# A change to a kernel

A Trainium2 kernel in Tile for eight cores. Each change is traced through the code before it is run; then its result is given, and at the end why.

## The inputs

From the reference program:

~~~python
kernel_name = 'mk_recurrent_d1_jaxref_r4_88aa77'
~~~

The reference program's inputs, by name, type and shape, before any split over the cores:

~~~text
L0_attn_x_bld: bfloat16 [4, 1024, 256]
L0_attn_Wq: bfloat16 [256, 16, 64]
L0_attn_Wkv_down: bfloat16 [256, 64]
L0_attn_Wk_up: bfloat16 [64, 16, 64]
L0_attn_Wv_up: bfloat16 [64, 16, 64]
L0_attn_Wout: bfloat16 [16, 64, 256]
L0_ffn_wqkv: bfloat16 [2, 256, 1536]
L0_ffn_q_scale: bfloat16 [2, 64]
L0_ffn_k_scale: bfloat16 [2, 64]
L0_ffn_wo: bfloat16 [2, 512, 256]
L0_ffn_ln_g: bfloat16 [2, 256]
L0_ffn_ln_b: bfloat16 [2, 256]
L0_ffn_w1: bfloat16 [2, 256, 1364]
L0_ffn_b1: bfloat16 [2, 1364]
L0_ffn_w2: bfloat16 [2, 682, 256]
L0_ffn_b2: bfloat16 [2, 256]
~~~

## The kernel

This version passes the check below. Parts that the changes do not touch are left out, as marked.

~~~python
import contextlib
import numpy as np
import ml_dtypes
import concourse.bass as bass
import concourse.tile as tile
from concourse import mybir
BF = mybir.dt.bfloat16
F32 = mybir.dt.float32
AF = mybir.ActivationFunctionType
ALU = mybir.AluOpType
AX = mybir.AxisListType
PSUM = bass.MemoryType.PSUM
G8 = [list(range(8))]
# ... lines 14 to 21 left out
def _tables():
    p = np.arange(640) - 128.0
    half = np.arange(0, 64, 2, dtype=np.float64)
    inv = 1.0 / 10000.0 ** (half / 64)
    fr = p[:, None] * inv[None]
    base = (half + 0.4 * 64) / (1.4 * 64)
    sc = base[None] ** ((p - 192.0) / 64.0)[:, None]
    c, s = np.cos(fr), np.sin(fr)
    def pack(cq, ck):
        t = np.stack([cq, ck], 1)
        return t.reshape(5, 128, 128).transpose(1, 0, 2).copy()
    C = pack(8 * np.concatenate([c * sc, c * sc], -1), np.concatenate([c / sc, c / sc], -1))
    S = pack(8 * np.concatenate([-s * sc, s * sc], -1), np.concatenate([-s / sc, s / sc], -1))
# ... lines 35 to 41 stand in the diff
        self.eng = {}
        self.slots = {k: [0.0] * n for k, n in slots.items()}
        self.events = {}
        self.tasks = []
        self.session = False
        self.names, self.log = [], []
    def add(self, gen, prio, t=0.0):
        k = [gen, prio, t, None, len(self.names), 0, None]
        self.names.append(gen.__name__)
        self.log.append([])
        self.tasks.append(k)
        k[3] = next(gen)
    def start_of(self, k):
        r = k[3]
        t = 0.0
        for e in r["need"]:
# ... lines 58 to 60 left out
        for tag, n in r["al"].items():
# ... lines 62 to 67 left out
        t0 = {e: max(t, k[2] + (0.05 if e == k[6] else 0.2), self.eng.get(e, 0.0)) for e, _ in r["eng"]}
        return min((t0[e] + c, t0[e], c, e) for e, c in r["eng"])[1:]
    def rank(self, k):
        r = RANK[k[4]] if self.ranked else []
        return r[k[5]] - k[1] if k[5] < len(r) else -k[1]
    def run(self):
        while self.tasks:
# ... lines 75 to 79 left out
            _, (t, cost, eng), k = best
            r = k[3]
            self.log[k[4]].append(r)
            k[5] += 1
            for tag, n in r["al"].items():
# ... lines 85 to 89 left out
            try:
                k[3] = k[0].send(eng)
            except StopIteration:
                self.tasks.remove(k)
            self.eng[eng] = end
            k[2] = end
            k[6] = eng
            for tag, n in r["fr"].items():
                self.slots[tag] += [end + 0.2] * n
            for e, d in r["ev"].items():
# ... lines 100 to 102 left out
def St(eng, cost, need=(), al=None, fr=None, ev=None, ex=False, gl=None):
    engs = [(eng, cost)] if isinstance(eng, str) else list(zip(eng, cost))
    return dict(eng=engs, need=need, al=al or {}, fr=fr or {}, ev=ev or {}, ex=ex, gl=gl)
def kernel(tc, ins, outs):
    nc = tc.nc
    pe, dve, act, pool, sp = nc.tensor, nc.vector, nc.scalar, nc.gpsimd, nc.sync
# ... lines 109 to 120 left out
    half_d = nc.inline_tensor(np.repeat((np.arange(8) % 2).astype(np.float32)[:, None], 128, 1), "c_half")
    def program(safe, badi):
        es = contextlib.ExitStack()
        with es:
            P = es.enter_context(tc.tile_pool(name=f"persist{int(safe)}", bufs=1))
            W = es.enter_context(tc.tile_pool(name=f"work{int(safe)}", bufs=2))
            W1 = es.enter_context(tc.tile_pool(name=f"work1{int(safe)}", bufs=1))
            W3 = es.enter_context(tc.tile_pool(name=f"work3{int(safe)}", bufs=3))
            W6 = es.enter_context(tc.tile_pool(name=f"work6{int(safe)}", bufs=6))
            W4 = es.enter_context(tc.tile_pool(name=f"work4{int(safe)}", bufs=4))
# ... lines 131 to 133 left out
            EXPSET = "natural_log_exp_and_others"
            NOSYNC = mybir.DependencyInfo(mybir.DependencyClass.NoSync, mybir.DependencyReason.DATA)
            actst = {"pre": act.preload_act_table_set(EXPSET), "seg": []}
            def nosync(frm, to):
                if not (safe or MANUAL):
                    tc.add_manual_dep(frm.ins, to.ins.name, NOSYNC, reason="act tables")
# ... lines 140 to 147 left out
            def mmtile(shape, dt=F32):
                return PMM.tile(shape, dt, name="mm", tag="mm")
            xin = ins["L0_attn_x_bld"]
            x_own = P.tile([128, 4, 256], BF, name="x_own")
# ... lines 152 to 154 left out
            ident = P.tile([128, 128], BF, name="ident")
# ... lines 156 to 162 left out
            w2 = [P.tile([128, 6, 256], BF, name=f"w2{l}") for l in range(2)]
# ... lines 164 to 199 left out
            sp.dma_start(out=vz[0:4, 0:682], in_=ins["L0_ffn_b1"].rearrange("l (a n) -> (l a) n", a=2))
            sp.dma_start(out=vz[4:6, 0:256], in_=ins["L0_ffn_b2"][:, :])
            sp.dma_start(out=vz[6:8, 0:256], in_=ins["L0_ffn_ln_g"][:, :])
            sp.dma_start(out=vz[8:10, 0:256], in_=ins["L0_ffn_ln_b"][:, :])
# ... lines 204 to 206 left out
            ones1 = P.tile([128, 128], BF, name="ones1")
            dve.memset(ones1[:], 1.0)
# ... lines 209 to 223 left out
            def rview(t, size, i, n):
                return t[:, i:i + 2 * (size + 1)].rearrange("p (c n) -> p c n", c=2)[:, :, :n]
# ... lines 226 to 229 left out
            def ln_rstd(g):
                sl = slice(4 * g, 4 * g + 4)
                rsqrt_act(rst[:, sl], mv[:, sl, 1], lnt[:, sl], bias=epst[:])
            def ln_apply(g, xs):
                for n in range(4):
                    m = 4 * g + n
                    dve.tensor_scalar(xn[:, m, :], xs[:, n, :], mv[:, m, 0:1], rst[:, m:m + 1], op0=ALU.subtract, op1=ALU.mult)
            def ln_T(g, c):
                pt = mmtile([128, 4, 128], BF)
                for k in range(4):
                    pe.transpose(pt[:, k, :], xn[:, 4 * g + k, c * 128:(c + 1) * 128], ident[:])
                return pt[:].rearrange("p a b -> p (a b)")
            own_cols = [Hs[0][:, 128:640], Hs[0][:, HS + 129:HS + 641]]
            ln_stats(0, x_own)
            ln_rstd(0)
            ln_apply(0, x_own)
            for c, f in ((0, act.copy), (1, dve.tensor_copy)):
                f(own_cols[c], ln_T(0, c))
            def a_own():
                for c in range(2):
                    yield St("DVE", 0.25, ev={f"xw{c}": 0})
                    dve.tensor_copy(xpad[:, c, bass.ds(half * 512 + 129, 512)], own_cols[c])
            def a_oth():
                yield St("DVE", 1.9)
# ... lines 254 to 256 left out
                yield St("DVE", 1.1)
                ln_apply(1, x_oth)
                for c in range(2):
                    yield St("PE", 0.45, al={"mm": 1})
                    pt = ln_T(1, c)
                    who = yield St(("ACT", "DVE"), (0.5, 0.35), fr={"mm": 1}, ev={f"xo{c}": 0.3})
                    dst = xpad[:, c, bass.ds((1 - half) * 512 + 129, 512)]
                    (act.copy if who == "ACT" else dve.tensor_copy)(dst, pt)
                yield St("DVE", 0.4, ev={"h0": 0}, need=["xo0", "xo1"])
                v = xpad[:, 0, bass.ds((1 - half) * 512 + 129 + 384, 128)]
                dve.tensor_scalar(Hs[0][:, 0:128], v, hv[:, 0:1], None, op0=ALU.mult)
                v = xpad[:, 1, bass.ds((1 - half) * 512 + 129 + 383, 129)]
                dve.tensor_scalar(Hs[0][:, HS:HS + 129], v, hv[:, 0:1], None, op0=ALU.mult)
            TC = [P.tile([128, 5, 2, 64], BF, name=f"TC{l}") for l in range(2)]
            TS = [P.tile([128, 5, 2, 64], BF, name=f"TS{l}") for l in range(2)]
            def b_tab(l):
                c4 = tcb.rearrange("p w (a d) -> p w a d", a=2)
                s5 = tsb.rearrange("p w (a d) -> p w a d", a=2)
                for w in (4, 3, 2, 1, 0):
                    yield St("Pool", 0.8, ev={f"tab{l}{w}": 0})
                    pool.tensor_tensor(TC[l][:, w], c4[:, w], qk_s[l][:], op=ALU.mult)
                    q5 = qk_s[l][:].rearrange("p a (e d) -> p a e d", e=2)
                    pool.tensor_tensor(
                        TS[l][:, w].rearrange("p a (e d) -> p a e d", e=2),
                        s5[:, w].rearrange("p a (e d) -> p a e d", e=2),
                        q5[:, :, ::-1, :], op=ALU.mult)
            cB = [P.tile([128, 1], F32, name=f"cB{l}") for l in range(2)]
            def shift_from_sq(dst, b2, mul):
                pool.tensor_scalar(dst, b2, 1e-12, None, op0=ALU.max)
                eact(dst, dst, AF.Ln)
                eact(dst, dst, AF.Exp, scale=0.5)
                pool.tensor_scalar(dst, dst, -mul, 78.0, op0=ALU.mult, op1=ALU.add)
# ... lines 289 to 294 stand in the diff
                dve.tensor_tensor(pm[:], s2[:, :, 0:32], s2[:, :, 32:64], op=ALU.max)
                pr2 = W1.tile([128, 32], F32, name="pr2", tag="pr2")
                dve.tensor_tensor(pr2[:], pm[:, 0, :], pm[:, 1, :], op=ALU.mult)
                b2 = W.tile([128, 1], F32, name="b2", tag="b2")
                dve.reduce_max(b2[:], pr2[:], axis=AX.X)
                yield St("ACT", 0.8, ex=True, ev={f"cB{l}": 0.6})
                shift_from_sq(cB[l][:], b2[:], 8.2)
            cols = P.tile([128, 6, 16], F32, name="cols")
            NST = 256
            stats = P.tile([128, NST], F32, name="stats")
            scount = [0]
            def stat_slot(n):
# ... lines 307 to 310 left out
            if safe:
                dve.tensor_scalar(hneg[:], hv[:], 1.0, 1e30, op0=ALU.subtract, op1=ALU.mult)
# ... lines 313 to 327 left out
            yTs = [P.tile([128, 4, 512], BF, name=f"yT{Q}", tag=f"yT{Q}") for Q in range(2)]
            MM = {"mm": 1}
            AD = ("ACT", "DVE")
            def cpy(who, o, i):
                (act.copy if who == "ACT" else dve.tensor_copy)(o, i)
            def a_lat():
                yield St("Pool", 0.6, need=["xo0", "xo1", "xw0", "xw1"])
# ... lines 335 to 337 left out
                pool.tensor_copy(wdd[:], wd[:, :, None, :].to_broadcast([128, 2, 2, 64]))
                for Q in range(2):
                    yield St("PE", 0.5, al=MM)
                    ps = mmtile([128, 512])
                    for c in range(2):
                        pe.matmul(ps[:], wdd[:, c].rearrange("p a d -> p (a d)"), xpad[:, c, 129 + 512 * Q:129 + 512 * (Q + 1)], start=(c == 0), stop=(c == 1))
                    who = yield St(AD, (0.5, 0.6), fr=MM, ev={f"latT{Q}": 0})
                    cpy(who, latT[:, 512 * Q:512 * (Q + 1)], ps[:])
                yield St("Pool", 2.1)
                pool.tensor_tensor(lsq[:], latT[:], latT[:], op=ALU.mult)
                for Q in range(2):
                    yield St("PE", 0.3, al=MM)
                    ps = mmtile([128, 512])
                    pe.matmul(ps[:], ones1[:], lsq[:, 512 * Q:512 * (Q + 1)], start=True, stop=True)
                    yield St("DVE", 0.6, fr=MM)
                    dve.reduce_max(lm2[:, Q:Q + 1], ps[:], axis=AX.X)
                yield St("DVE", 0.1, ev={"lm": 0})
                dve.tensor_tensor(lm[:], lm2[:, 0:1], lm2[:, 1:2], op=ALU.max)
            def a_lat2():
                yield St("PE", 0.8, al=MM, need=["latT0"])
                ps = mmtile([128, 8, 64])
# ... lines 359 to 361 left out
                who = yield St(AD, (0.5, 0.6), fr=MM, ev={"lat": 0})
                cpy(who, lat[:, :, 0:64], ps[:])
            def a_wp():
                for src, BD, ev in ((wk_sb, BDk, "bdk"), (wv_sb, BDv, "bdv")):
                    yield St("PE", 0.3, al=MM, need=["latT0"])
                    pt = mmtile([128, 4, 64], BF)
                    for j in range(4):
                        pe.transpose(pt[:, j, :], src[:, j * 128:(j + 1) * 128], ident[0:64, 0:64])
                    yield St("ACT", 0.6, fr=MM, ev={ev: 0})
                    act.copy(BD[0:64, :, 0:64], pt[0:64, :, :])
                    act.copy(BD[64:128, :, 64:128], pt[64:128, :, :])
                for j2 in range(2):
                    yield St("PE", 0.5, al=MM)
                    pt = mmtile([128, 2, 2, 128], BF)
                    for jj in range(2):
                        for c in range(2):
                            pe.transpose(pt[:, jj, c, :], wq_sb[:, c, (2 * j2 + jj) * 128:(2 * j2 + jj + 1) * 128], ident[:])
                    who = yield St(AD, (0.5, 0.35), fr=MM)
                    cpy(who, WqT[:, 2 * j2:2 * j2 + 2, :].rearrange("p j d -> p (j d)"), pt[:].rearrange("p j c d -> p (j c d)"))
                for c in range(2):
                    yield St("PE", 0.3, al=MM)
                    ps = mmtile([128, 4, 128])
# ... lines 384 to 441 left out
            def a_v():
                av = None
                for i, (Q, j, R, si) in enumerate(steps):
                    G = 2 * Q + R
                    diag = si == G
                    yield St("PE", 0.37, need=[f"ax{i}"], al={"av": 1} if si == 0 else None, fr={"pa": 1}, ev={f"un{Q}{j}{R}": 0} if diag else None)
# ... lines 448 to 461 left out
                    yield St("DVE", 0.6, fr={"av": 1}, al=None if R else {"yn": 1}, ev={f"yn{Q}{j}": 0} if R else None)
                    if R == 0:
                        yns[Q, j] = W.tile([128, 4, 128], BF, name="yn", tag="yn")
# ... lines 465 to 469 left out
                    dve.tensor_tensor(yn[:, 2 * R:2 * R + 2, :].rearrange("p q (e d) -> p e q d", e=2), av[:, :, :, 0:64],
                                      rv[:, :, :, None].to_broadcast([128, 2, 2, 64]), op=ALU.mult)
            def softmax_rows(sS, n, pieces):
                mx = W.tile([128, pieces], F32, name="mx", tag="mx")
                v = sS[:, 0:n].rearrange("p (a b) -> p a b", a=pieces)
                dve.reduce_max(mx[:], v, axis=AX.X)
                dve.tensor_tensor(v, v, mx[:, :, None].to_broadcast([128, pieces, n // pieces]), op=ALU.subtract)
                pS = W1.tile([128, 1024], BF, name="pS", tag="pS")
                eact(pS[:, 0:n], sS[:, 0:n], AF.Exp)
                pt = mmtile([128, 8, 128], BF)
                for k in range(n // 128):
                    pe.transpose(pt[:, k, :], pS[:, 128 * k:128 * (k + 1)], ident[:])
                pT = W1.tile([128, 8, 128], BF, name="pT", tag="pT")
                dve.tensor_copy(pT[:, 0:n // 128, :], pt[:, 0:n // 128, :])
                return pT
            def a_safe():
                for Q in range(2):
                    for j in range(4):
                        yield St("PE", 20.0, need=[f"cA{Q}", "lat"], al={"mm": 1, "st": 2, "av": 1, "yn": 1}, fr={"mm": 1, "st": 2, "av": 1}, ex=True, ev={f"yn{Q}{j}": 0})
                        yn = yns[Q, j] = W.tile([128, 4, 128], BF, name="yn", tag="yn")
                        for R in range(2):
                            av = PAV.tile([128, 2, 2, 65], F32, name="av", tag="av")
                            for e in range(2):
                                sl = slice(64 * e, 64 * e + 64)
                                for qt in range(2):
                                    T = 4 * Q + 2 * R + qt
                                    n = 128 * (T + 1)
                                    sp_ = PST.tile([128, 1024], F32, name="st", tag="st")
                                    for c0 in range(0, n, 512):
                                        c1 = min(n, c0 + 512)
                                        pe.matmul(sp_[:, c0:c1], qps[Q][sl, j, 256 * R + 128 * qt:256 * R + 128 * qt + 128], latT[sl, c0:c1], start=True, stop=True)
                                    sS = W1.tile([128, 1024], F32, name="sS", tag="sS")
# ... lines 502 to 510 left out
                            dve.tensor_tensor(yn[:, 2 * R:2 * R + 2, :].rearrange("p q (e d) -> p e q d", e=2), av[:, :, :, 0:64],
                                              rv[:, :, :, None].to_broadcast([128, 2, 2, 64]), op=ALU.mult)
            def a_y(Q):
                for j in range(4):
                    yield St("PE", 0.45, al=MM, fr={"yn": 1}, need=[f"yn{Q}{j}"])
                    pt = mmtile([128, 4, 128], BF)
                    for qt in range(4):
                        pe.transpose(pt[:, qt, :], yns[Q, j][:, qt, :], ident[:])
                    who = yield St(AD, (0.5, 0.35), fr=MM, ev={f"y{Q}{j}": 0})
                    cpy(who, yTs[Q][:, j, :], pt[:].rearrange("p a b -> p (a b)"))
            def a_out(Q):
                for c in range(2):
                    yield St("PE", 0.9, al=MM, need=[f"y{Q}{j}" for j in range(4)] + ["wo20", "wo21"])
                    ps = mmtile([128, 512])
                    for j in range(4):
                        pe.matmul(ps[:], Wo2[:, j, c * 128:(c + 1) * 128], yTs[Q][:, j, :], start=(j == 0), stop=(j == 3))
                    who = yield St(AD, (0.5, 0.6), fr=MM, ev={f"s{Q}{c}": 0})
# ... lines 528 to 541 stand in the diff
                    dve.tensor_tensor(s_own[:, cs], s_all[:, bass.ds(half, 1), cs].rearrange("p a b -> p (a b)"), s_rcv[c][:, bass.ds(partner, 1), :].rearrange("p a b -> p (a b)"), op=ALU.add)
            s_own = P.tile([128, 1024], F32, name="s_own")
            def bcast(dst, src):
                with tc.collective(replica_groups=G8, shared_outs=[dst[:]], sems=1) as cc:
                    (recv,) = cc.sems
                    inc = cc.remote_dma_broadcast_einops(dst[:], src[:], remote_sem=recv, repeat="R p f -> S p R f")
                    cc.wait_inc(recv, inc if isinstance(inc, int) else 16, acquire=[dst[:]])
            KT = [[P.tile([128, 4, 128], BF, name=f"kT{w}") for w in range(5)]] * 2
            VA = [[P.tile([128, 8, 65], BF, name=f"va{w}") for w in range(5)]] * 2
            for l in range(1):
                for w in range(5):
                    if w == 0:
                        pool.tensor_copy(VA[l][w][:, :, 64], hv[:].to_broadcast([128, 8]))
                    else:
                        pool.memset(VA[l][w][:, :, 64:65], 1.0)
# ... lines 557 to 563 stand in the diff
                    return [] if w > 1 else ["h0"]
                return {4: ["y1_1"], 3: ["y1_1", "y1_0"], 2: ["y1_0"], 1: ["y1_0", "halo"], 0: ["halo"]}[w]
            def b_projmm(l, w, a):
                hv_ = hview(Hs[l], HS, 128 * w, 128)
                ps = mmtile([128, 512])
                for c in range(2):
                    pe.matmul(ps[:], hv_[:, c, :], wqkv[l][:, c, a * 512:(a + 1) * 512], start=(c == 0), stop=(c == 1))
                return ps
            def b_v(l, w):
                yield St("PE", 0.6, al=MM, need=b_need(l, w))
                ps = b_projmm(l, w, 2)
                who = yield St(AD, (0.5, 0.6), fr=MM, ev={f"v{l}{w}": 0})
                cpy(who, VA[l][w][:, :, 0:64], ps[:].rearrange("p (h d) -> p h d", d=64))
            def b_qk(l, w):
                aa = (0, 1) if w else (1,)
                na = len(aa)
                yield St("PE", 0.6 * na, al={"mm": na, "bq": 1}, need=b_need(l, w))
# ... lines 581 to 588 left out
                for a in aa:
                    who = yield St(("Pool", "ACT"), (1.1, 0.55))
# ... lines 591 to 593 left out
                    else:
                        pool.tensor_tensor(sq[a][:], qb[a][:], qb[a][:], op=ALU.mult)
                for a in aa:
                    yield St("DVE", 0.6)
                    dve.reduce_sum(n2[:, a, :], sq[a][:].rearrange("p (h d) -> p h d", d=64), axis=AX.X)
# ... lines 599 to 601 left out
                eact(nn, nn, AF.Ln, scale=float(2.0 ** 24))
                eact(rv, nn, AF.Exp, scale=-0.5, bias=k24[:])
                for a in aa:
                    yield St("DVE", 1.3, need=[f"tab{l}{w}"])
                    qr = W3.tile([128, 8, 64], BF, name="qr", tag="qr")
                    dve.tensor_tensor(qr[:], qb[a][:].rearrange("p (h d) -> p h d", d=64), rr[:, a, :, None].to_broadcast([128, 8, 64]), op=ALU.mult)
                    qc = W3.tile([128, 512], BF, name="qc", tag="qc")
                    qs = W3.tile([128, 512], BF, name="qs", tag="qs")
                    dve.tensor_tensor(qc[:].rearrange("p (h d) -> p h d", d=64), qr[:], TC[l][:, w, a, None, :].to_broadcast([128, 8, 64]), op=ALU.mult)
                    dve.tensor_tensor(qs[:].rearrange("p (h e d) -> p h e d", e=2, d=32),
                                      qr[:].rearrange("p h (e d) -> p h e d", e=2)[:, :, ::-1, :],
                                      TS[l][:, w, a, None, :].rearrange("p h (e d) -> p h e d", e=2).to_broadcast([128, 8, 2, 32]), op=ALU.mult)
                    yield St("PE", 0.6, al={"mm": 1, "qT": 1} if a == 0 else MM, fr={"bq": 1} if a == aa[-1] else None)
                    pt = mmtile([128, 4, 128])
                    for j in range(4):
                        pe.matmul(pt[:, j, :], qc[:, j * 128:(j + 1) * 128], ident[:], start=True, stop=False)
                        pe.matmul(pt[:, j, :], qs[:, j * 128:(j + 1) * 128], ident[:], start=False, stop=True)
                    who = yield St(AD, (0.5, 0.6), fr=MM, ev={f"{'qk'[a]}{l}{w}": 0})
                    if a == 0:
                        QTs[l, w] = W3.tile([128, 4, 128], BF, name="qT", tag="qT")
                        cpy(who, QTs[l, w][:], pt[:])
                    else:
                        cpy(who, KT[l][w][:], pt[:])
            def b_attn(l, w):
                yield St("PE", 0.4, al={"st": 1, "pa": 2, "at": 1}, need=[f"k{l}{w}", f"k{l}{w - 1}", f"q{l}{w}", f"v{l}{w}", f"v{l}{w - 1}"])
# ... lines 627 to 630 left out
                on = W.tile([128, 4, 2, 64], BF, name="on", tag="on")
                sls = [slice(0, 64), slice(64, 128)]
                def sc(b):
                    st2[b] = PST.tile([128, 2, 4, 128], F32, name="st", tag="st")
                    if b:
                        for m in range(2):
                            for e in range(2):
                                pe.matmul(st2[b][:, e], msk_t[sls[e], m, :], msk_t[sls[e], 2 + m, None, :].to_broadcast([64, 4, 128]), start=(m == 0), stop=False, skip_group_check=True)
# ... lines 639 to 641 left out
                def ex(b):
                    p2 = W6.tile([128, 2, 4, 128], BF, name="pa", tag="pa")
                    eact(p2[:], st2[b][:], AF.Exp, bias=cB[l][:])
# ... lines 645 to 648 left out
                def pv(e):
                    av = mmtile([128, 4, 65])
                    avs.append(av)
# ... lines 652 to 654 left out
                def nrm(e):
# ... lines 656 to 659 left out
                    dve.tensor_tensor(on[:, :, e, :], av[:, :, 0:64], rc[:, :, None].to_broadcast([128, 4, 64]), op=ALU.mult)
                def soft():
                    sc(0)
                    yield St("ACT", 1.0, ex=True, fr={"st": 1}, need=[f"cB{l}"])
                    ex(0)
                    yield St("PE", 0.6, al={"st": 1}, fr={"qT": 1})
# ... lines 666 to 668 left out
                    yield St("PE", 0.3, al=MM)
                    pv(0)
                    yield St("DVE", 0.6, fr=MM)
                    nrm(0)
                    yield St("PE", 0.3, al=MM, fr={"pa": 2})
                    pv(1)
                    yield St("DVE", 0.6, fr=MM)
                    nrm(1)
                def exact():
                    yield St("PE", 10.0, ex=True, fr={"st": 1, "pa": 2, "qT": 1}, al={"mm": 2})
                    for e in range(2):
# ... lines 680 to 683 left out
                        sS = W1.tile([128, 1024], F32, name="sS", tag="sS")
# ... lines 685 to 688 left out
                        if w == 1:
                            dve.tensor_scalar(v[:, :, 0], v[:, :, 0], hneg[:, 0:1], None, op0=ALU.add)
                        pT = softmax_rows(sS, 1024, 4)
                        av = mmtile([128, 4, 65])
                        avs.append(av)
# ... lines 694 to 697 left out
                    yield St("DVE", 0.1, fr={"mm": 2})
                yield from (exact() if safe else soft())
                yield St("PE", 0.45, al=MM)
                pt = mmtile([128, 4, 128], BF)
                for j in range(4):
                    pe.transpose(pt[:, j, :], on[:, j].rearrange("p e d -> p (e d)"), ident[:])
                who = yield St(AD, (0.5, 0.35), fr=MM)
                oT = W.tile([128, 4, 128], BF, name="oT", tag="oT")
                cpy(who, oT[:], pt[:])
                yield St("PE", 0.6, al=MM, fr={"at": 1})
                ps = mmtile([128, 2, 128])
                for c in range(2):
                    for j in range(4):
                        pe.matmul(ps[:, c, :], wo[l][:, j, c * 128:(c + 1) * 128], oT[:, j, :], start=(j == 0), stop=(j == 3))
                yield St("DVE", 0.35, fr=MM, ev={f"x2{l}{w}": 0})
                p0 = 128 * (w - 1)
                dve.tensor_tensor(rview(H2[l], H2S, p0, 128), ps[:], rview(Hs[l], HS, 128 * w, 128), op=ALU.add)
            def b_ffn(l, g):
                p0, n = 256 * g, 256
                hh = hview(H2[l], H2S, p0, n)
                yield St("PE", 0.25, al=MM, need=[f"x2{l}{w}" for w in ((4, 3, 2) if g else (2, 1))] + ([] if g else [f"col{l}"]))
                ps = mmtile([128, n])
                for c in range(2):
                    pe.matmul(ps[:], onesm[:], hh[:, c, :], start=(c == 0), stop=(c == 1))
                yield St("DVE", 1.0, fr=MM)
                hc = W.tile([128, 2, n], BF, name="hc", tag="hc")
                dve.tensor_tensor(hc[:], hh, ps[:, None, :].to_broadcast([128, 2, n]), op=ALU.subtract)
                sq = W.tile([128, 2, n], BF, name="hsq", tag="hsq")
                dve.tensor_tensor(sq[:], hc[:], hc[:], op=ALU.mult)
                yield St("PE", 0.25, al=MM)
                ps = mmtile([128, n])
                for c in range(2):
                    pe.matmul(ps[:], onesm[:], sq[:, c, :], start=(c == 0), stop=(c == 1))
                yield St("ACT", 0.8, ex=True, fr=MM)
                ve = W.tile([128, n], F32, name="ve", tag="ve")
                rs = W.tile([128, n], BF, name="rs", tag="rs")
                rsqrt_act(rs[:], ps[:], ve[:], bias=epst[:])
                yield St("DVE", 0.9)
                hn = W.tile([128, 2, n], BF, name="hn", tag="hn")
                dve.tensor_tensor(hn[:], hc[:], rs[:, None, :].to_broadcast([128, 2, n]), op=ALU.mult)
                for c in range(2):
                    dve.tensor_scalar(hn[:, c, :], hn[:, c, :], cols[:, c, 6 + l:7 + l], cols[:, c, 8 + l:9 + l], op0=ALU.mult, op1=ALU.add)
                hT = W.tile([128, 6, n], BF, name="hT", tag="hT")
                pss = {}
                def mm1(i):
                    ps = pss[i] = mmtile([128, 2, n])
# ... lines 744 to 746 left out
                gels = []
                ges = {}
                def gelu(i):
                    ge = ges[i] = W3.tile([128, n], BF, name="ge", tag="ge")
                    r = act.activation(ge[:], pss[i][:, 1, :], AF.Gelu, bias=cols[:, i, 2 * l + 1:2 * l + 2])
                    if i == 0:
                        for q in actst["seg"]:
                            nosync(r, q)
                        actst["seg"] = []
                    else:
                        nosync(r, gels[0])
                    gels.append(r)
                yield St("PE", 1.0, al={"mm": 2}, need=[])
                mm1(0)
                mm1(1)
                for i in range(6):
                    last = i == 5
                    lastg = l == 1 and g == 0
                    fin = last and lastg
                    yield St("ACT", 0.65, gl="begin" if i == 0 else ("end" if last and not fin else None), fr=MM if i >= 4 else None,
                             need=["yn13"] if lastg and i == 0 else [], ev={"gopen": 0} if lastg and i == 0 else None)
                    gelu(i)
                    actst["gels"] = gels
                    if last:
                        if not fin:
                            pre = act.preload_act_table_set(EXPSET)
                            for q in gels:
                                nosync(pre, q)
                            actst["pre"] = pre
# ... lines 776 to 781 stand in the diff
                    for i in range(6):
                        pe.matmul(ps[:, c, :], w2[l][:, i, c * 128:(c + 1) * 128], hT[:, i, :], start=(i == 0), stop=(i == 5))
                yield St("DVE", 0.8, fr=MM, ev={f"y{l + 1}_{g}": 0})
                res = rview(H2[l], H2S, p0, n)
                if l == 0:
                    dst = rview(Hs[1], HS, 128 + p0, n)
                else:
                    if not gts:
                        gts.append(P.tile([128, 2, 512], F32, name="gT", tag="xsb"))
                    dst = gts[0][:, :, p0:p0 + n]
                for c in range(2):
                    dve.scalar_tensor_tensor(dst[:, c, :], ps[:, c, :], cols[:, c, 4 + l:5 + l], res[:, c, :], op0=ALU.add, op1=ALU.add)
            def b_col(l):
                yield St("Pool", 0.3, need=[f"x2{l}4"], ev={f"colx{l}": 8.0})
                r = send_col(l)
                yield St("DVE", 0.2, need=[f"colx{l}"], ev={f"col{l}": 0})
                recv_col(l, r)
            def b_halo():
                yield St("Pool", 0.6, need=["y1_1", "tab00", "tab10"], ev={"halox": 9.0})
# ... lines 801 to 805 left out
                bcast(m2r, m2s)
                yield St("DVE", 0.4, need=["halox"], ev={"halo": 0})
                rv = m2r[:, bass.ds(partner, 1), :].rearrange("p a b -> p (a b)")
                dve.tensor_scalar(Hs[1][:, 0:128], rv[:, 0:128], hv[:, 0:1], None, op0=ALU.mult)
                dve.tensor_scalar(Hs[1][:, HS:HS + 129], rv[:, 128:257], hv[:, 0:1], None, op0=ALU.mult)
            def b_cols():
                yield St("PE", 0.2, al=MM, need=["k04"])
                pt = mmtile([128, 6, 16])
                for i in range(6):
                    pe.matmul(pt[:, i, :], vz[:, i * 128:(i + 1) * 128], ident[:, 0:16], start=True, stop=True)
                yield St("DVE", 0.2, fr=MM)
                dve.tensor_copy(cols[:], pt[:])
            def recv_col(l, rcv):
                dve.tensor_scalar(H2[l][:, H2S:H2S + 1], rcv[:, bass.ds(partner, 1), :].rearrange("p a b -> p (a b)"), hv[:, 0:1], None, op0=ALU.mult)
            def send_col(l):
                m = P.tile([128, 1], BF, name=f"ms{l}")
                r = P.tile([128, 8, 1], BF, name=f"mr{l}")
                pool.tensor_copy(m[:], H2[l][:, H2S + 512:H2S + 513])
                bcast(r, m)
# ... lines 825 to 873 stand in the diff
                D.add(gen, PA0 + 0.01 * i)
            for i, gen in enumerate(((a_safe(),) if safe else (a_s(), a_x(), a_v())) + (a_y(0), a_y(1), a_out(0), a_out(1), a_exch())):
                D.add(gen, PA1 + 0.01 * i)
            pr = PB
            for l in range(2):
                for w in (4, 3, 2, 1, 0):
                    D.add(b_qk(l, w), pr)
                    D.add(b_v(l, w), pr + 0.01)
                    if w < 4:
                        D.add(b_attn(l, w + 1), pr - 0.01)
                    pr += 0.02
                D.add(b_ffn(l, 1), pr - 0.06)
                D.add(b_ffn(l, 0), pr - 0.03)
                D.add(b_col(l), PB)
            D.add(b_halo(), PB)
            D.add(b_cols(), PB)
            for g in (1, 0):
                D.add(b_final(g), PB)
            if not safe:
                D.add(b_flag(), 0.0)
            with tc.manual_schedule(engines=None if safe else MANUAL) if safe or MANUAL else contextlib.nullcontext():
                D.run()
    with tc.tile_pool(name="flag", bufs=1) as FP:
        badi = FP.tile([128, 1], mybir.dt.int32, name="badi")
        program(False, badi)
        reg = nc.values_load(badi[0:1, 0:1])
        with tc.If(reg > 0):
            program(True, None)
~~~

## The check

Each version is built for the chip and then run in the instruction-level simulator with its race detector on. The run must end, and the outputs must be finite and agree with the reference within bounds. A version can fail by a data race, a semaphore race, a deadlock, NaN or inf, wrong values, a read of memory that it has not written, or a refusal by the build. The simulator fills memory that was never written with NaN and refuses most reads of bytes that still belong to an earlier tile. Tile gives a tile its slot at its first write; tiles of one tag take their slots in the order in which the code first writes them, while other ready work may be reordered; a deadlock over slots is found when the kernel is built. The race detector takes semaphore waits and drains, with what follows from them, as order. Queue order serves between TensorE's matmuls and transposes, except in the row-tile case below; on another engine it does not order a compute instruction's write after an earlier compute instruction's read, whatever the distance. It also counts as data races, when nothing orders them, two engines on one PSUM bank and 32-partition quadrant, reads included; two matmuls from different row tiles of one tiling mode into one bank and quadrant; and two Pool instructions in which different Q7 cores both read or both write the same 16 partitions, the cores being counted from each operand's start partition. A wait on an engine's compute instruction covers its earlier compute instructions. Most reads of SBUF or PSUM bytes last written under another tensor's name are refused, padding included.

## Change 1, to the kernel above

~~~diff
--- before.py
+++ after.py
@@ -35,7 +35,7 @@
     return C.astype(np.float32), S.astype(np.float32)
 WINDOW = 0.3
 MANUAL = None
-RANK = [[35.6, 34.6, 28.2, 27.2, 22.6], [52.8, 51.8, 50.8, 49.8, 48.8], [77.6, 76.9], [13.4, 12.7], [82.1, 81.7], [107.1, 105.0, 104.4, 103.1, 102.5, 101.8, 101.1, 92.3], [95.1, 94.3, 93.6, 91.7, 91.0, 90.2, 87.9, 87.4, 86.6, 86.1, 85.3], [68.3, 67.3], [93.0, 92.5, 91.7, 91.2, 90.4, 89.7, 89.0, 88.3, 87.6, 87.1, 86.4, 85.9], [83.0, 82.3, 81.5, 80.2, 79.7, 78.9, 78.2, 77.4, 76.1, 75.6, 74.8, 74.1, 73.3, 72.0, 71.5, 70.7, 70.0, 69.2, 67.9, 67.4, 66.6], [69.2, 68.5, 67.7, 66.4, 65.9, 65.1, 64.4, 63.6, 62.3, 61.8, 61.0, 60.3, 59.5, 58.2, 57.7, 56.9, 56.2, 55.4, 54.1, 53.6, 52.8], [-8.6, -9.1, -9.9, -10.4], [66.3, 65.3, 64.1, 63.1, 62.1, 60.9, 59.9, 58.9, 57.7, 56.7, 55.7, 54.5, 53.5, 52.3, 51.1, 50.1, 48.9, 47.7, 46.5, 45.5, 44.3, 43.1, 42.1, 40.9, 39.7, 38.5, 37.5, 36.3, 35.1, 34.1, 32.9, 31.7, 30.5, 29.5, 28.3, 27.1, 26.1, 24.9, 23.7, 22.5], [65.6, 64.6, 63.4, 62.4, 61.4, 60.2, 59.2, 58.2, 57.0, 56.0, 55.0, 53.8, 52.8, 51.6, 50.4, 49.4, 48.2, 47.0, 45.8, 44.8, 43.6, 42.4, 41.4, 40.2, 39.0, 37.8, 36.8, 35.6, 34.4, 33.4, 32.2, 31.0, 29.8, 28.8, 27.6, 26.4, 25.4, 24.2, 23.0, 21.8], [54.6, 54.0, 53.2, 52.7, 52.1, 51.3, 50.7, 49.9, 49.3, 48.8, 48.0, 47.4, 46.6, 46.0, 45.5, 44.7, 44.1, 43.3, 42.7, 42.2, 41.4, 40.8, 40.2, 39.7, 38.9, 38.3, 37.7, 37.1, 36.6, 35.8, 35.2, 34.6, 34.1, 33.3, 32.7, 32.1, 31.6, 31.0, 30.2, 29.6, 29.0, 28.5, 27.7, 27.1, 26.5, 26.0, 25.4, 24.6, 24.0, 23.5, 22.9, 22.1, 21.5, 20.9, 20.4, 19.8], [19.1, 18.5, 17.8, 17.1, 16.5, 15.8, 15.1, 14.5], [24.7, 24.1, 23.4, 22.7, 22.0, 21.4, 20.7, 20.1], [13.7, 12.6, 11.8, 10.7], [13.2, 12.1, 11.3, 10.2], [8.9, 8.3, 7.9, 7.3, -1.4, -2.2], [97.0, 95.6, 94.8, 94.0, 92.7, 91.4, 90.6, 89.8, 89.1, 87.6, 86.8, 86.0, 84.5, 83.7], [76.1, 75.3], [94.5, 93.1, 92.3, 91.5, 90.2, 88.9, 88.1, 87.3, 86.6, 85.1, 84.3, 83.5, 82.0, 81.2], [119.0, 118.2], [80.7, 80.1, 78.9, 78.1, 76.9, 76.4, 75.6, 75.1, 74.3, 73.6, 72.9, 72.1], [204.4, 203.0, 202.2, 201.4, 200.1, 198.8, 198.0, 197.2, 196.5, 195.0, 194.2, 193.4, 191.9, 191.1], [75.2, 74.4], [73.6, 73.0, 71.8, 71.0, 69.8, 69.3, 68.5, 68.0, 67.2, 66.5, 65.8, 65.1], [86.9, 85.5, 84.7, 83.9, 82.6, 81.3, 80.5, 79.7, 79.0, 77.5, 76.7, 75.9, 74.4, 73.6], [77.8, 77.0], [71.4, 70.8, 69.6, 68.8, 67.6, 67.1, 66.3, 65.8, 65.0, 64.3, 63.6, 62.9], [73.1, 72.3, 71.5, 70.2, 69.4, 68.7, 67.2, 66.4], [74.8, 74.0], [92.4, 91.8, 90.6, 89.8, 88.6, 88.1, 87.3, 86.8, 86.0, 85.3, 84.6, 83.8], [96.4, 96.0, 94.7, 94.3, 93.3, 92.2, 91.0, 90.1, 89.3, 88.4, 87.6, 86.7, 85.9, 84.1], [62.2, 61.7, 60.5, 60.1, 59.1, 58.0, 56.8, 55.9, 55.1, 54.2, 53.4, 52.5, 51.7, 49.9], [64.5, 56.0], [49.7, 48.3, 47.5, 46.7, 45.4, 44.1, 43.3, 42.5, 41.8, 40.3, 39.5, 38.7, 37.2, 36.4], [35.1, 34.3], [48.4, 47.0, 46.2, 45.4, 44.1, 42.8, 42.0, 41.2, 40.5, 39.0, 38.2, 37.4, 35.9, 35.1], [35.9, 35.1], [35.5, 34.9, 33.7, 32.9, 31.7, 31.2, 30.4, 29.9, 29.1, 28.4, 27.7, 26.9], [40.6, 39.2, 38.4, 37.6, 36.3, 35.0, 34.2, 33.4, 32.7, 31.2, 30.4, 29.6, 28.1, 27.3], [38.9, 38.1], [26.8, 26.2, 25.0, 24.2, 23.0, 22.5, 21.7, 21.2, 20.4, 19.7, 19.0, 18.2], [42.3, 40.9, 40.1, 39.3, 38.0, 36.7, 35.9, 35.1, 34.4, 32.9, 32.1, 31.3, 29.8, 29.0], [-2.7, -3.5], [27.2, 26.6, 25.4, 24.6, 23.4, 22.9, 22.1, 21.6, 20.8, 20.1, 19.4, 18.6], [30.3, 29.5, 28.7, 27.4, 26.6, 25.9, 24.4, 23.6], [-44.0, -44.8], [16.4, 15.8, 14.6, 13.8, 12.6, 12.1, 11.3, 10.8, 10.0, 9.3, 8.6, 7.8], [18.4, 17.9, 16.7, 16.3, 15.3, 14.2, 13.0, 12.1, 11.3, 10.4, 9.6, 8.8, 7.9, 6.1], [27.5, 27.0, 25.8, 25.4, 24.4, 23.3, 22.1, 21.2, 20.4, 19.5, 18.7, 17.9, 17.0, 15.2], [1.4, -7.1], [52.2, 42.4], [14.3, 13.9], [-2.6, -3.4, -4.8, -5.5, -6.1], [-20.1, -20.9, -22.3, -23.0, -23.6], [15.7, 15.0, 6.5, 6.1]]
+RANK = [[35.6, 34.6, 28.2, 27.2, 22.6], [52.8, 51.8, 50.8, 49.8, 48.8], [77.6, 76.9], [13.4, 12.7], [82.1, 81.7], [107.1, 105.0, 104.4, 103.1, 102.5, 101.8, 101.1, 92.3], [95.1, 94.3, 93.6, 91.7, 91.0, 90.2, 87.9, 87.4, 86.6, 86.1, 85.3], [68.3, 67.3], [93.0, 92.5, 91.7, 91.2, 90.4, 89.7, 89.0, 88.3, 87.6, 87.1, 86.4, 85.9], [83.0, 82.3, 81.5, 80.2, 79.7, 78.9, 78.2, 77.4, 76.1, 75.6, 74.8, 74.1, 73.3, 72.0, 71.5, 70.7, 70.0, 69.2, 67.9, 67.4, 66.6], [69.2, 68.5, 67.7, 66.4, 65.9, 65.1, 64.4, 63.6, 62.3, 61.8, 61.0, 60.3, 59.5, 58.2, 57.7, 56.9, 56.2, 55.4, 54.1, 53.6, 52.8], [-8.6, -9.1, -9.9, -10.4], [66.3, 65.3, 64.1, 63.1, 62.1, 60.9, 59.9, 58.9, 57.7, 56.7, 55.7, 54.5, 53.5, 52.3, 51.1, 50.1, 48.9, 47.7, 46.5, 45.5, 44.3, 43.1, 42.1, 40.9, 39.7, 38.5, 37.5, 36.3, 35.1, 34.1, 32.9, 31.7, 30.5, 29.5, 28.3, 27.1, 26.1, 24.9, 23.7, 22.5], [65.6, 64.6, 63.4, 62.4, 61.4, 60.2, 59.2, 58.2, 57.0, 56.0, 55.0, 53.8, 52.8, 51.6, 50.4, 49.4, 48.2, 47.0, 45.8, 44.8, 43.6, 42.4, 41.4, 40.2, 39.0, 37.8, 36.8, 35.6, 34.4, 33.4, 32.2, 31.0, 29.8, 28.8, 27.6, 26.4, 25.4, 24.2, 23.0, 21.8], [54.6, 54.0, 53.2, 52.7, 52.1, 51.3, 50.7, 49.9, 49.3, 48.8, 48.0, 47.4, 46.6, 46.0, 45.5, 44.7, 44.1, 43.3, 42.7, 42.2, 41.4, 40.8, 40.2, 39.7, 38.9, 38.3, 37.7, 37.1, 36.6, 35.8, 35.2, 34.6, 34.1, 33.3, 32.7, 32.1, 31.6, 31.0, 30.2, 29.6, 29.0, 28.5, 27.7, 27.1, 26.5, 26.0, 25.4, 24.6, 24.0, 23.5, 22.9, 22.1, 21.5, 20.9, 20.4, 19.8], [19.1, 18.5, 17.8, 17.1, 16.5, 15.8, 15.1, 14.5], [24.7, 24.1, 23.4, 22.7, 22.0, 21.4, 20.7, 20.1], [13.7, 12.6, 11.8, 10.7], [13.2, 12.1, 11.3, 10.2], [8.9, 7.9, 7.3, -1.4, -2.2], [97.0, 95.6, 94.8, 94.0, 92.7, 91.4, 90.6, 89.8, 89.1, 87.6, 86.8, 86.0, 84.5, 83.7], [76.1, 75.3], [94.5, 93.1, 92.3, 91.5, 90.2, 88.9, 88.1, 87.3, 86.6, 85.1, 84.3, 83.5, 82.0, 81.2], [119.0, 118.2], [80.7, 80.1, 78.9, 78.1, 76.9, 76.4, 75.6, 75.1, 74.3, 73.6, 72.9, 72.1], [204.4, 203.0, 202.2, 201.4, 200.1, 198.8, 198.0, 197.2, 196.5, 195.0, 194.2, 193.4, 191.9, 191.1], [75.2, 74.4], [73.6, 73.0, 71.8, 71.0, 69.8, 69.3, 68.5, 68.0, 67.2, 66.5, 65.8, 65.1], [86.9, 85.5, 84.7, 83.9, 82.6, 81.3, 80.5, 79.7, 79.0, 77.5, 76.7, 75.9, 74.4, 73.6], [77.8, 77.0], [71.4, 70.8, 69.6, 68.8, 67.6, 67.1, 66.3, 65.8, 65.0, 64.3, 63.6, 62.9], [73.1, 72.3, 71.5, 70.2, 69.4, 68.7, 67.2, 66.4], [74.8, 74.0], [92.4, 91.8, 90.6, 89.8, 88.6, 88.1, 87.3, 86.8, 86.0, 85.3, 84.6, 83.8], [96.4, 96.0, 94.7, 94.3, 93.3, 92.2, 91.0, 90.1, 89.3, 88.4, 87.6, 86.7, 85.9, 84.1], [62.2, 61.7, 60.5, 60.1, 59.1, 58.0, 56.8, 55.9, 55.1, 54.2, 53.4, 52.5, 51.7, 49.9], [64.5, 56.0], [49.7, 48.3, 47.5, 46.7, 45.4, 44.1, 43.3, 42.5, 41.8, 40.3, 39.5, 38.7, 37.2, 36.4], [35.1, 34.3], [48.4, 47.0, 46.2, 45.4, 44.1, 42.8, 42.0, 41.2, 40.5, 39.0, 38.2, 37.4, 35.9, 35.1], [35.9, 35.1], [35.5, 34.9, 33.7, 32.9, 31.7, 31.2, 30.4, 29.9, 29.1, 28.4, 27.7, 26.9], [40.6, 39.2, 38.4, 37.6, 36.3, 35.0, 34.2, 33.4, 32.7, 31.2, 30.4, 29.6, 28.1, 27.3], [38.9, 38.1], [26.8, 26.2, 25.0, 24.2, 23.0, 22.5, 21.7, 21.2, 20.4, 19.7, 19.0, 18.2], [42.3, 40.9, 40.1, 39.3, 38.0, 36.7, 35.9, 35.1, 34.4, 32.9, 32.1, 31.3, 29.8, 29.0], [-2.7, -3.5], [27.2, 26.6, 25.4, 24.6, 23.4, 22.9, 22.1, 21.6, 20.8, 20.1, 19.4, 18.6], [30.3, 29.5, 28.7, 27.4, 26.6, 25.9, 24.4, 23.6], [-44.0, -44.8], [16.4, 15.8, 14.6, 13.8, 12.6, 12.1, 11.3, 10.8, 10.0, 9.3, 8.6, 7.8], [18.4, 17.9, 16.7, 16.3, 15.3, 14.2, 13.0, 12.1, 11.3, 10.4, 9.6, 8.8, 7.9, 6.1], [27.5, 27.0, 25.8, 25.4, 24.4, 23.3, 22.1, 21.2, 20.4, 19.5, 18.7, 17.9, 17.0, 15.2], [1.4, -7.1], [52.2, 42.4], [14.3, 13.9], [-2.6, -3.4, -4.8, -5.5, -6.1], [-20.1, -20.9, -22.3, -23.0, -23.6], [15.7, 15.0, 6.5, 6.1]]
 class Driver:
     def __init__(self, slots, ranked):
         self.ranked = ranked
@@ -289,6 +289,8 @@
                 pool.tensor_scalar(dst, dst, 0.0, None, op0=ALU.min)
             def b_cb(l):
                 yield St("DVE", 0.5)
+                if l == 0:
+                    dve.tensor_scalar(b2h[:], cols[:, 0:2, 5], 0.5, None, op0=ALU.mult)
                 s2 = W1.tile([128, 2, 64], F32, name="s2", tag="s2")
                 dve.tensor_tensor(s2[:], qk_s[l][:], qk_s[l][:], op=ALU.mult)
                 pm = W1.tile([128, 2, 32], F32, name="pm", tag="pm")
@@ -528,14 +530,18 @@
                     cpy(who, s_all[:, Q, c * 512:(c + 1) * 512], ps[:])
             def a_exch():
                 s_rcv = [P.tile([128, 8, 512], BF, name=f"s_rcv{c}", tag=f"rcv{c}") for c in range(2)]
+                s_snd = None
                 for c in range(2):
                     cs = slice(512 * c, 512 * c + 512)
                     yield St("DVE", 0.4, need=[f"s0{c}", f"s1{c}", "s01"])
                     if c == 0:
                         s_snd = P.tile([128, 1024], BF, name="s_snd", tag="yT0")
                     dve.tensor_copy(s_snd[:, cs], s_all[:, bass.ds(1 - half, 1), cs].rearrange("p a b -> p (a b)"))
-                    yield St("Pool", 0.2, ev={f"sx{c}": 9.0})
-                    bcast(s_rcv[c], s_snd[:, cs])
+                yield St("Pool", 5.0, ev={"sx0": 0.0, "sx1": 0.8})
+                with tc.collective(replica_groups=G8, shared_outs=[s_rcv[0][:], s_rcv[1][:]], sems=2) as cc:
+                    incs = [cc.remote_dma_broadcast_einops(s_rcv[c][:], s_snd[:, 512 * c:512 * c + 512], remote_sem=cc.sems[c], repeat="R p f -> S p R f") for c in range(2)]
+                    for c in range(2):
+                        cc.wait_inc(cc.sems[c], incs[c] if isinstance(incs[c], int) else 16, acquire=[s_rcv[c][:]])
                 for c in range(2):
                     cs = slice(512 * c, 512 * c + 512)
                     yield St("DVE", 0.6, need=[f"sx{c}"], ev={f"sown{c}": 0})
@@ -557,7 +563,6 @@
             H2S = 514
             H2 = [P.tile([128, 3 * H2S + 8], BF, name=f"H2_{l}") for l in range(2)]
             gts = []
-            obs = []
             QTs = {}
             def b_need(l, w):
                 if l == 0:
@@ -776,6 +781,16 @@
                     dve.scalar_tensor_tensor(hT[:, i, :], pss[i][:, 0, :], cols[:, i, 2 * l:2 * l + 1], ges[i][:], op0=ALU.add, op1=ALU.mult)
                     if i + 2 < 6:
                         mm1(i + 2)
+                if l == 1 and g == 0:
+                    yield St("PE", 0.6, al={"mm": 2}, ev={"y2_0": 0})
+                    for c in range(2):
+                        lps.append(mmtile([128, n]))
+                        pe.matmul(lps[c][:], ident[:], rview(H2[l], H2S, p0, n)[:, c, :], start=True, stop=False)
+                        for i in range(5):
+                            pe.matmul(lps[c][:], w2[l][:, i, c * 128:(c + 1) * 128], hT[:, i, :], start=False, stop=False)
+                    for c in range(2):
+                        pe.matmul(lps[c][:], w2[l][:, 5, c * 128:(c + 1) * 128], hT[:, 5, :], start=False, stop=True)
+                    return
                 yield St("PE", 1.6, al=MM)
                 ps = mmtile([128, 2, n])
                 for c in range(2):
@@ -825,49 +840,59 @@
                 return r
             def b_final(g):
                 p0 = 256 * g
+                nf = 2 if g and not safe else 0
+                sg = s_own[:].rearrange("p (c n) -> p c n", c=2)[:, :, p0:p0 + 256]
+                pr = W.tile([128, 2, 256], BF, name="pr", tag="pr")
+                th = W1.tile([128, 2, 256], F32, name="th", tag="th")
+                u = W1.tile([128, 2, 256], F32, name="u", tag="u")
                 yield St("ACT", 0.55, need=[f"y2_{g}", "gopen"])
-                gv = gts[0][:, :, p0:p0 + 256]
-                th = W1.tile([128, 2, 256], F32, name="th", tag=f"th")
-                r = act.activation(th[:], gv, AF.Tanh, scale=0.5)
-                nosync(r, actst["gels"][0])
-                yield St("DVE", 1.3, need=["sown0", "sown1"])
-                u = W1.tile([128, 2, 256], F32, name="u", tag="u")
-                dve.scalar_tensor_tensor(u[:], th[:], 1.0, gv, op0=ALU.add, op1=ALU.mult)
-                pr = W.tile([128, 2, 256], BF, name="pr", tag="pr")
-                dve.scalar_tensor_tensor(pr[:], u[:], 0.5, s_own[:].rearrange("p (c n) -> p c n", c=2)[:, :, p0:p0 + 256], op0=ALU.mult, op1=ALU.mult)
+                if g:
+                    r = act.activation(th[:], gts[0][:, :, p0:p0 + 256], AF.Tanh, scale=0.5)
+                    nosync(r, actst["gels"][0])
+                    yield St("DVE", 1.3, need=["sown0", "sown1"])
+                    dve.scalar_tensor_tensor(u[:], th[:], 1.0, gts[0][:, :, p0:p0 + 256], op0=ALU.add, op1=ALU.mult)
+                    dve.tensor_tensor(pr[:], u[:], sg, op=ALU.mult)
+                else:
+                    for c in range(2):
+                        r = act.activation(th[:, c, :], lps[c][:], AF.Tanh, scale=0.5, bias=b2h[:, c:c + 1])
+                        nosync(r, actst["gels"][0])
+                    yield St("DVE", 1.3, need=["sown0", "sown1"], fr={"mm": 2})
+                    for c in range(2):
+                        dve.scalar_tensor_tensor(u[:, c, :], lps[c][:], cols[:, c, 5:6], sg[:, c, :], op0=ALU.add, op1=ALU.mult)
+                    for c in range(2):
+                        dve.scalar_tensor_tensor(pr[:, c, :], th[:, c, :], 1.0, u[:, c, :], op0=ALU.add, op1=ALU.mult)
                 yield St("PE", 0.45, al=MM)
                 pt = mmtile([128, 2, 2, 128], BF)
-                for k in range(2):
-                    for c in range(2):
+                for c in range(2):
+                    for k in range(2):
                         pe.transpose(pt[:, k, c, :], pr[:, c, k * 128:(k + 1) * 128], ident[:])
-                yield St("DVE", 0.4, fr=MM)
-                if not obs:
-                    obs.append(P.tile([128, 4, 256], BF, name="ob", tag="yT1"))
-                ob = obs[0]
-                dve.tensor_tensor(ob[:, 2 * g:2 * g + 2, :], pt[:].rearrange("p k c d -> p k (c d)"), x_own[:, 2 * g:2 * g + 2, :], op=ALU.add)
-                yield St("Pool", 0.3)
-                orcv = P.tile([128, 8, 512], BF, name=f"orcv{g}", tag=f"rcv{g}")
-                bcast(orcv, ob[:, 2 * g:2 * g + 2, :].rearrange("p k d -> p (k d)"))
+                yield St("DVE", 0.4, fr=MM, need=["flag"] if nf else [])
+                ob = P.tile([128, 1024], BF, name=f"ob{g}", tag=f"yT{g}")
+                dve.scalar_tensor_tensor(ob[:, 0:512].rearrange("p (k d) -> p k d", k=2), pt[:].rearrange("p k c d -> p k (c d)"), 0.5, x_own[:, 2 * g:2 * g + 2, :], op0=ALU.mult, op1=ALU.add)
+                if nf:
+                    dve.tensor_copy(ob[:, 512:514], fs[:].to_broadcast([128, 2]))
+                yield St("Pool", 3.5)
+                orcv = P.tile([128, 8, 512 + nf], BF, name=f"orcv{g}", tag=f"rcv{g}")
+                bcast(orcv, ob[:, 0:512 + nf])
+                orcvs[g] = orcv
                 for b in range(4):
                     for hf in range(2):
-                        eng = sp if (b * 2 + hf) % 2 else act
                         r0 = 512 * hf + 256 * g
-                        eng.dma_start(out=out[b, r0:r0 + 256, :].rearrange("(k p) d -> p k d", p=128), in_=orcv[:, 2 * b + hf, :].rearrange("p (k d) -> p k d", k=2))
+                        sp.dma_start(out=out[b, r0:r0 + 256, :].rearrange("(k p) d -> p k d", p=128), in_=orcv[:, 2 * b + hf, 0:512].rearrange("p (k d) -> p k d", k=2))
+                if g == 0 and not safe:
+                    ps = mmtile([128, 8])
+                    pe.matmul(ps[:], ones1[:], orcvs[1][:, :, 512], start=True, stop=True)
+                    dve.reduce_max(sm[:], ps[:], axis=AX.X)
+                    dve.tensor_copy(badi[:], sm[:])
             def b_flag():
                 yield St("DVE", 0.5, need=[f"x21{w}" for w in (1, 2, 3, 4)] + ["yn13"], ev={"flag": 0})
-                sm = P.tile([128, 1], F32, name="sm")
                 dve.reduce_max(sm[:], stats[:, 0:scount[0]], axis=AX.X)
-                fs = P.tile([128, 1], BF, name="fs")
                 dve.tensor_scalar(fs[:], sm[:], 1e30, None, op0=ALU.is_gt)
-                yield St("Pool", 0.3, ev={"flagx": 8.0})
-                fr = P.tile([128, 8, 1], BF, name="fr")
-                bcast(fr, fs)
-                yield St("PE", 0.2, al=MM, need=["flagx"])
-                ps = mmtile([128, 8])
-                pe.matmul(ps[:], ones1[:], fr[:, :, 0], start=True, stop=True)
-                yield St("DVE", 0.2, fr=MM)
-                dve.reduce_max(sm[:], ps[:], axis=AX.X)
-                dve.tensor_copy(badi[:], sm[:])
+            lps = []
+            orcvs = {}
+            sm = P.tile([128, 1], F32, name="sm")
+            fs = P.tile([128, 1], BF, name="fs")
+            b2h = P.tile([128, 2], F32, name="b2h")
             D = Driver({"mm": 3, "st": 2, "av": 1, "pa": 6, "bq": 2, "qT": 3, "at": 2, "yn": 2}, bool(RANK) and not safe)
             PB, PA0, PA1 = 0.0, 0.0, 0.0
             for i, gen in enumerate((b_tab(0), b_tab(1), b_cb(0), b_cb(1), a_own(), a_oth(), a_lat(), a_lat2(), a_wp(), a_qproj(0), a_qproj(1), a_wo2())):
~~~

### Trace

1. Hunks in order.
 - `RANK`: entry 19 loses 8.3.
 - `b_cb`: for `l == 0`, a DVE `tensor_scalar` writes `b2h` from `cols[:, 0:2, 5]`.
 - `a_exch`: two broadcasts become one collective with `sems=2`, from `s_snd` (tag `yT0`) into `s_rcv[0..1]` (tags `rcv0`, `rcv1`).
 - `obs` goes.
 - `b_ffn`: for `l == 1 and g == 0`, two `mm` tiles in `lps` take residual plus W2, then return.
 - `b_final`: g=0 reads `lps`, `b2h` and `cols`; `ob{g}` has tag `yT{g}`, `orcv{g}` has tag `rcv{g}` and 512+nf columns; all output DMAs go on `sp`; the flag reduction moves here.
 - `b_flag`: one step left; `sm`, `fs`, `b2h`, `lps`, `orcvs` are made before the Driver.

2. `RANK`. `a_exch` now yields DVE, DVE, Pool, DVE, DVE: 5 steps, and entry 19 has 5 values. `b_final` still yields ACT, DVE, PE, DVE, Pool: 5, matching [-2.6 ... -6.1]. `b_flag` uses one of four values; `rank` indexes by step, so the rest are unused. Nothing is out of range.

3. `b_cb`. The new line reads `cols`. Which instruction writes those bytes, and is it issued first? The printed writer is in `b_cols`: `dve.tensor_copy(cols[:], pt[:])`, in its second step. Its first step carries `need=["k04"]`. `b_cb` opens with `yield St("DVE", 0.5)`, with no need and no slots.

4. Driver order by hand. Tasks are numbered as added: `b_tab(0)` 0, `b_tab(1)` 1, `b_cb(0)` 2. So `RANK[2] = [77.6, 76.9]`. From the end: `b_flag` is [15.7, ...], `b_final(0)` [-20.1, ...], `b_final(1)` [-2.6, ...], `b_cols` [14.3, 13.9]. The copy into `cols` ranks 13.9 against 77.6. The `b_cb(0)` step is startable from t=0 whenever DVE is free, so at no moment can the `b_cols` DVE step start earlier on DVE.

5. Can a busy DVE push `b_cb(0)` behind `b_cols`? Higher-ranked DVE work may delay it (`a_oth` at 107.1, `b_qk(0,4)` in the 80s and 90s), but the `b_cols` DVE step at 13.9 always loses to 77.6 when both want DVE. Its PE step must also follow `k04`, which is raised only after the matmul and copy stages of `b_qk(0,4)`. The selection lines 75 to 79 are left out, but `rank` and `start_of` both favour `b_cb(0)`. So the read of `cols` is issued before its write.

6. Does Tile mend this? Tile builds dependencies from earlier accesses in issue order. A read issued before any write has no producer to wait on; the later `tensor_copy` becomes a write after that read, not its source. `cols = P.tile([128, 6, 16], F32, name="cols")` is only a declaration and gets its slot at first write. No memset of `cols` is printed; lines 307 to 327 are partly left out and are not guessed at. On the printed lines `b_cb(0)` reads 2 columns per partition that nothing has written.

7. Consequence downstream: `b2h` is computed once, from those bytes, and never recomputed after `b_cols`. It is the bias of `act.activation(th[:, c, :], lps[c][:], AF.Tanh, scale=0.5, bias=b2h[:, c:c + 1])`. Unwritten memory holds NaN, so NaN would follow if the read itself were let through. The read comes first.

8. `a_exch`. Both halves of `s_snd` are written by the two DVE steps before the Pool step. Semaphore c is incremented by broadcast c and waited on by `wait_inc(cc.sems[c], ...)`, so no wait can be met by the other's increments. `s_own` is formed per c after `sx{c}`. `s_snd` shares tag `yT0` with `yTs[0]`; the readers of `yTs[0]` produce `s00` and `s01`, and both are needed at or before the first copy.

9. `b_ffn` with l=1, g=0. The `mm` pool has 3 slots. Each of steps i=4 and i=5 frees one, then `al={"mm": 2}` takes two for `lps`, leaving one. `b_final(0)` frees 2 at its DVE step before it asks for `pt`. Each `lps[c]` is [128, 256] fp32, 1 KiB in its own 2 KiB bank, opened once with `start=True` and closed with `stop=True` on i=5. The Trainium skill says `first_mm` clears only its own bank, so interleaving the two groups is harmless.

10. `b_final`. DVE operands: `lps[c]` is one PSUM tensor, `sg` is in SBUF, and `cols[:, c, 5:6]` is a [128,1] scalar, which is within the one-PSUM-input rule. The value is (ps + b2)·s·(tanh+1), and the 0.5 is applied at `pt`; tanh takes 0.5·ps + 0.5·b2, so the algebra holds. For g=1, `gts` is created by `b_ffn(1,1)` before `y2_1`.

11. Flag. `fs` is copied into `ob[:, 512:514]` after `need=["flag"]`, and column 512 of `orcvs[1]` is read in the last step of `b_final(0)`. Does `orcvs[1]` exist by then? `b_final(1)` ranks -2.6 to -6.1, above -20.1 and below, and `y2_1` comes before `y2_0`. Both share the W1 tags in that order, so it appears to. `badi` is written there and `values_load` follows.

12. Weighing. The collective, the PSUM groups and the flag move close on their lines. What remains is the read of `cols` in `b_cb(0)`, certain on the printed ranks and met near the start of the program, long before any NaN could reach Tanh. The forecast is a refused read of memory never written; NaN in the output is the second possibility.

Verdict before the run: it reads memory that it has not written, or goes out of bounds (chance of passing: 4 in 100).

### Result

The version read memory that it had not written, or went out of bounds.

~~~text
concourse.bass_interp.WorkerFailure: Worker process crashed during simulation: 1 (exit code 1), 2 (exit code 1), 3 (exit code 1), 5 (exit code 1), 6 (exit code 1), 7 (exit code 1), 8 (exit code 1)
Worker 1 raised RuntimeError: Attempt to read data for sbuf tensor cols_242 (id: 47) accessed memory that's uninitialized
(The other workers' errors are in this exception's `raised`, and on stderr.)
~~~

## Trying a fix

Steps 3 to 6 already found this fault. The message's uninitialized `cols_242` is the tile `cols`, which `b_cb(0)` reads at rank 77.6 while its `tensor_copy` waits in `b_cols` at rank 13.9 behind `k04`. The read has to follow that copy, so the scaling moves there.

~~~diff
--- before.py
+++ after.py
@@ -290,6 +290,4 @@
             def b_cb(l):
                 yield St("DVE", 0.5)
-                if l == 0:
-                    dve.tensor_scalar(b2h[:], cols[:, 0:2, 5], 0.5, None, op0=ALU.mult)
                 s2 = W1.tile([128, 2, 64], F32, name="s2", tag="s2")
                 dve.tensor_tensor(s2[:], qk_s[l][:], qk_s[l][:], op=ALU.mult)
@@ -831,4 +829,5 @@
                 yield St("DVE", 0.2, fr=MM)
                 dve.tensor_copy(cols[:], pt[:])
+                dve.tensor_scalar(b2h[:], cols[:, 0:2, 5], 0.5, None, op0=ALU.mult)
             def recv_col(l, rcv):
                 dve.tensor_scalar(H2[l][:, H2S:H2S + 1], rcv[:, bass.ds(partner, 1), :].rearrange("p a b -> p (a b)"), hv[:, 0:1], None, op0=ALU.mult)
~~~

The copy fills all of `cols`, and Tile orders the read of column 5 after it; `b_final(0)` uses `b2h` only much later. No step's cost, need or slot count changes, so the Driver's order stands, and that order got through the build. The early stop may have hidden a later fault in the merged collective, in the reuse of tags `yT0` and `rcv1`, or in the flag's new path. Their lines look closed, so a pass is likely. Chance of passing: 82 in 100.

The patched version passed the check.

The run confirms that scaling after the copy closes the fault and that the rest of the change passes with it; no hunk was tested alone, and the patched version was not run on a chip. The patch cures the fault: the same DVE operation stands behind its source in one task, so that order rests on neither rank nor need. It gives up only the early slot in `b_cb`. No other printed early task reads `cols`.

## Why change 1 failed

Tile draws dependencies from the order in which instructions are traced, so a read traced before its producer gets no wait on it. That rule decides the case, and it comes from how the builder works; the refusal itself is the checker's. Before the change, the printed readers of `cols` stood in `b_ffn`, which the drive order placed after the copy.

A chip would be harmed too: the read stands before the write in the same engine's program, so `b2h` would hold half of whatever those bytes held before, computed once, as the bias of the final Tanh.

The trace in hindsight. The forecast was right. Steps 3 to 6 decided it, and they hold.

Step 4's "at no moment can the `b_cols` DVE step start earlier" and step 5's reading of the choice rested partly on the left-out selection lines, which step 5 admits. Step 11 ended on "so it appears to", a judgement from ranks; the patched version keeps those lines, so the check accepted that order. The result settles the doubt in step 6 about an unseen memset of `cols`: none had covered all the bytes read by then. Steps 8 to 10 trace lines that the patched version also has, and it passed with them.

To carry over. When a derived constant is hoisted into an early task of a generator-driven schedule, find the task that writes its source and check, from needs and ranks, that the write is traced before the new read, or put the read behind the write in that task.
